# A change to a kernel

A Trainium2 kernel in raw Bass. Each change is traced through the code before it is run; then its result is given, and at the end why.

## The inputs

From the reference program:

~~~python
kernel_name = 'mk_seq_preln_d2_jaxref_r8_9b7748'
~~~

The reference program's inputs, by name, type and shape:

~~~text
L0_attn_x: float32 [1, 1024, 256]
L0_attn_Wq: float32 [256, 2048]
L0_attn_Wk: float32 [256, 2048]
L0_attn_Wv: float32 [256, 2048]
L0_attn_Wo: float32 [2048, 256]
L0_attn_betas: float32 [1, 16, 1, 128]
L0_ffn_gate_w: float32 [16, 256]
L0_ffn_w_gate_up: float32 [16, 256, 352]
L0_ffn_w_down: float32 [16, 176, 256]
L0_ffn_shared_gate_up: float32 [256, 704]
L0_ffn_shared_down: float32 [352, 256]
L1_attn_W_Q: float32 [256, 256]
L1_attn_W_K: float32 [256, 256]
L1_attn_W_V: float32 [256, 256]
L1_ffn_router_w: float32 [8, 256]
L1_ffn_gate_w: float32 [8, 176, 256]
L1_ffn_up_w: float32 [8, 176, 256]
L1_ffn_down_w: float32 [8, 256, 176]
~~~

## The kernel

This version passes the check below. Parts that the changes do not touch are left out, as marked.

~~~python
from contextlib import ExitStack
import concourse.bass as bass
from concourse import mybir
F32 = mybir.dt.float32
F32R = mybir.dt.float32r
BF16 = mybir.dt.bfloat16
ALU = mybir.AluOpType
ACT = mybir.ActivationFunctionType
AX = mybir.AxisListType
P = 128
T = 1024
D = 256
NT = T // P
KD = D // P
HALF = T // 2
TPH = NT // 2
EPS = 1e-5
H, DK, SEG = 16, 128, 64
# ... lines 19 to 31 left out
class Norm:
# ... lines 33 to 50 left out
    def invert(self, pool, n, half):
        tiles = slice(half * TPH, (half + 1) * TPH)
# ... lines 53 to 55 left out
    def statistics(self, dve, n, half, loaded=None):
        tiles = range(half * TPH, (half + 1) * TPH)
# ... lines 58 to 64 left out
        dve.wait_ge(self.mean_var_done, NT * n + (half + 1) * TPH)
        at = slice(half * TPH, (half + 1) * TPH)
        dve.tensor_scalar(self.var_eps[:, at], self.mean_var[:, at, 1], EPS, None, ALU.add)\
           .then_inc(self.var_eps_done, 1)
    def normalise(self, dve, n, half):
        dve.wait_ge(self.rstd_done, 2 * n + half + 1)
        for j in range(half * TPH, (half + 1) * TPH):
            dve.tensor_scalar(self.xn[n][:, j, :], self.x[:, j, :], self.mean_var[:, j, 0:1],
                              self.rstd[:, j:j + 1], ALU.subtract, ALU.mult).then_inc(self.xn_done, 1)
    def turn(self, pe, n, half, banks):
        for k in range(KD):
            b = KD * half + k
            pe.wait_ge(self.xn_done, NT * n + (half + 1) * TPH)
            for t in range(TPH):
                last = pe.transpose(banks[b][:, t * P:(t + 1) * P],
                                    self.xn[n][:, half * TPH + t, k * P:(k + 1) * P], self.ident[:, :])
# ... lines 81 to 107 left out
class ExpertTiles:
    def __init__(self, experts, weights, shared):
# ... lines 110 to 112 left out
        self.before = [("shared", j, min(P, SHARED - j * P)) for j in range(-(-SHARED // P))] if shared else []
        self.before += [("expert", j, P) for j in range(self.peeled)]
        self.turns = (n_tiles - self.peeled) // 2
        nb = len(self.before)
        self.par_of = [(q - nb) % 2 for q in range(nb)]
    def load(self, sp, stage, tile, loaded):
        kind, j, rows = tile
        w = self.weights
        if kind == "shared":
            gate = w["shared_gate_up"][:, j * P:j * P + rows]
            up = w["shared_gate_up"][:, SHARED + j * P:SHARED + j * P + rows]
            down = w["shared_down"][j * P:j * P + rows, :]
# ... lines 125 to 127 left out
        for i, src in ((0, gate), (1, up)):
            dst = stage[:, i, :].rearrange("p (k n) -> p k n", k=KD)[:, :, 0:rows]
            sp.dma_start(dst, src.rearrange("(k p) n -> p k n", p=P)).then_inc(loaded, 16)
        sp.dma_start(stage[0:rows, 2, :], down).then_inc(loaded, 16)
    def load_first(self, sp, carried):
        for q in range(2):
            self.load(sp, carried.tiles[self.par_of[q]], self.before[q], carried.tile_loaded[q])
def split3(pe, out, stationary, moving, first, last, **kw):
    (sh, sl), (mh, ml) = stationary, moving
    pe.matmul(out, sh, mh, start=first, stop=False, **kw)
    pe.matmul(out, sh, ml, start=False, stop=False, **kw)
    return pe.matmul(out, sl, mh, start=False, stop=last, **kw)
def delta_attention(nc, outer, norm, carried, x, ident, ident_ready, scratch, x_in, Wq, Wk, Wv, Wo, betas, mask_in,
                    place_in, next_tiles):
    with ExitStack() as ctx:
# ... lines 143 to 148 left out
        A = [bank(f"ahead{i}") for i in range(2)]
# ... lines 150 to 155 left out
        w_staged = norm.xn[1][:, 0:TPH, :].rearrange("p t d -> p (t d)").rearrange("p (k n) -> p k n", k=KD)
        probs = norm.xn[1][:, TPH:NT, :].rearrange("p t d -> p (t d)").rearrange("p (t c) -> p t c", c=P)
# ... lines 158 to 166 left out
        sk = [sb(f"sigma_k{i}", [P, HALF]) for i in range(2)]
        skt = sb("sigma_k_tokens", [P, HQ, NT, DK])
        v = sb("v", [P, NT, HQ * DK])
        read = sb("memory_reading", [P, 2, HQ, TPH, DK])
        att = sb("attT", [P, 2, HQ, HALF])
        mz = [sb(f"memory_copy{g}", [P, GROUP, MC]) for g in range(2)]
        nr = [sb(f"denominators{g}", [P, GROUP]) for g in range(2)]
        dl = [[sb(f"minus_delta{g}{par}", [P, GROUP, MC]) for par in range(2)] for g in range(2)]
        sm = sb("scores", [P, NT, SEG])
        mx, ssum, rs = sb("score_max", [P, NT]), sb("exp_sum", [P, NT]), sb("exp_sum_inverse", [P, NT])
        y_out, y_in = sb("out_rows", [P, D]), carried.y_in
        place = kT[:, 0, 0:HALF].rearrange("p (t c) -> p t c", c=P)
        at_start = [v[:, TPH + 2 * i:TPH + 2 * i + 2, :] for i in range(2)]
        x_space = x[:, :, :].rearrange("p t d -> p (t d)")
        e = [x_space[:, i * HALF:(i + 1) * HALF] for i in range(2)]
        pTs = [x_space[:, (2 + i) * HALF:(3 + i) * HALF] for i in range(2)]
        x_loaded, mask_loaded, beta_loaded = [sem(f"x_loaded{i}") for i in range(NT // 2)], sem("mask_loaded"), sem("beta_loaded")
        w_loaded, wo_loaded = sem("w_loaded"), sem("wo_loaded")
        start_loaded = [sem(f"start_loaded{i}") for i in range(2)]
        consts_set, beta_exp, beta_step, beta_q_set = (
            sem("consts_set"), sem("beta_exp"), sem("beta_step"), sem("beta_q_set"))
        high_done, low_done = sem("w_high_done"), sem("w_split_done")
        proj_ready, qk_copied, exp_capped, sigma_ready = (
            sem("proj_ready"), sem("qk_copied"), sem("exp_capped"), sem("sigma_ready"))
        sk_ready = sem("sigma_k_in_order")
        v_copied, skt_ready, skt_copied = sem("v_copied"), sem("sigma_k_turned"), sem("sigma_k_copied")
        upd_ready = [sem(f"memory_updated{g}") for g in range(2)]
        mem_copied = [sem(f"memory_copied{g}") for g in range(2)]
        kq_ready = [sem(f"readings_ready{g}") for g in range(2)]
        nr_ready = [sem(f"denominators_ready{g}") for g in range(2)]
        dl_ready = [sem(f"delta_ready{g}") for g in range(2)]
        read_ready = [sem(f"reading_scaled{g}") for g in range(2)]
        sc_ready, masked, max_ready, shifted, exp_ready = (
            sem("scores_ready"), sem("scores_masked"), sem("max_ready"), sem("scores_shifted"), sem("exp_ready"))
        sum_ready, inv_ready, p_ready = sem("exp_sum_ready"), sem("exp_sum_inverted"), sem("probs_ready")
        pT_ready, pTs_ready, bt_ready, bt_copied = (
            sem("probsT_ready"), sem("probsT_copied"), sem("local_ready"), sem("local_copied"))
        at_ready, att_ready, wo_ready, y_copied = (
            sem("readingT_ready"), sem("attT_ready"), sem("out_ready"), sem("out_copied"))
        y_stored, x_added, place_loaded, placed = (
            sem("out_stored"), sem("x_added"), sem("place_loaded"), sem("out_placed"))
        y_loaded, x_reloaded = ([sem(f"{n}{i}") for i in range(2)] for n in ("out_loaded", "x_reloaded"))
        norm.xn[0] = att[:, 0, :, :].rearrange("p h t -> p (h t)").rearrange("p (t d) -> p t d", d=D)
        norm_banks = [*A, *L]
        STAGES, STEPS = 2 * NQ, NSEG // 2
        early = SEG - SEG // NQ
        AHEAD_AT = {u: [("project", u)] for u in range(7)}
        AHEAD_AT |= {7: [("project", 7), ("turn", 0)], 8: [("turn", 1), ("project", 8)],
                     9: [("turn", 2), ("project", 9)], 10: [("turn", 3), ("project", 10)], 11: [("project", 11)]}
        AT_START = [("project", u) for u in range(9)] + [
            ("turn", 0), ("project", 9), ("turn", 1), ("project", 10), ("turn", 2), ("project", 11), ("turn", 3)]
# ... lines 218 to 223 stand in the diff
            turn(0, True, False)
            with engine.Fori(0, NQ - 2) as i:
                turn(i + 1, False, False)
            turn(NQ - 1, False, True)
        def w_cols(w, turn):
            return w[:, bass.ts(turn, HQ * DK)].rearrange("(k p) n -> p k n", p=P)
        with nc.Block() as block:
            @block.sync
            def _(sp):
                x_tiles = x_in.rearrange("a (t p) n -> p (a t) n", p=P)
                for t in range(0, NT, 2):
                    sp.dma_start(x[:, t:t + 2, :], x_tiles[:, t:t + 2, :]).then_inc(x_loaded[t // 2], 16)
                sp.dma_start(w_staged[:, :, :], w_cols(Wq, 0)).then_inc(w_loaded, 16)
                sp.dma_start(mask[:, :], mask_in).then_inc(mask_loaded, 16)
                sp.dma_start(beta_t[:, :], betas).then_inc(beta_loaded, 16)
                def load_weights(w, turn, splits):
                    sp.wait_ge(low_done, splits)
                    sp.dma_start(w_staged[:, :, :], w_cols(w, turn)).then_inc(w_loaded, 16)
                def store_out(it, half, n):
                    tokens = scratch.rearrange("(b s q h m) d -> b s q h m d", b=2, s=STEPS, h=HQ, m=4)
                    sp.wait_ge(y_copied, n + 1)
                    for h in range(HQ):
                        sp.dma_start(tokens[half, :, bass.ds(it, 1), h, :, :],
                                     y_out[32 * h:32 * h + 32, :]).then_inc(y_stored, 16)
                for i, w in enumerate((Wk, Wv)):
                    sp.dma_start(at_start[i][:, :, :], w_cols(w, 0)).then_inc(start_loaded[i], 16)
                sp.dma_start(wo[:, :, :], Wo.rearrange("(i p) n -> p i n", p=P)).then_inc(wo_loaded, 16)
                load_weights(Wq, 0, 1)
                load_weights(Wk, 0, 4)
                def turn(it, first, last):
                    load_weights(Wv, it, 6 * it + 5)
                    if not first:
                        store_out(it - 1, 0, 2 * it - 2)
                    if not last:
                        load_weights(Wq, it + 1, 6 * it + 6)
                        load_weights(Wk, it + 1, 6 * it + 7)
                        load_weights(Wv, it + 1, 6 * it + 8)
                    if not first:
                        store_out(it - 1, 1, 2 * it - 1)
                    if not last:
                        load_weights(Wq, it + 1, 6 * it + 9)
                        load_weights(Wk, it + 1, 6 * it + 10)
                all_turns(sp, turn)
                sp.wait_ge(sigma_ready, 8 * STAGES)
                sp.dma_start(x[:, 0:TPH, :], x_tiles[:, 0:TPH, :]).then_inc(x_reloaded[0], 16)
                sp.wait_ge(sc_ready, 2 * STAGES)
                sp.dma_start(place[:, :, :], place_in).then_inc(place_loaded, 16)
                sp.wait_ge(y_stored, 64 * (STAGES - 2))
                of_segment = scratch.rearrange("(b t par r) d -> b par r t d", b=2, t=TPH, par=2)
                for par in range(2):
                    sp.dma_start(y_in[1][par * SEG:par * SEG + early, :, :], of_segment[1, par, 0:early, :, :])\
# ... lines 275 to 277 left out
                sp.dma_start(x[:, TPH:NT, :], x_tiles[:, TPH:NT, :]).then_inc(x_reloaded[1], 16)
                store_out(NQ - 1, 0, STAGES - 2)
                sp.wait_ge(y_stored, 64 * (STAGES - 1))
                sp.dma_start(y_in[0], scratch.rearrange("(t p) d -> p t d", p=P)[:, 0:TPH, :]).then_inc(y_loaded[0], 16)
            @block.gpsimd
            def _(pool):
# ... lines 284 to 292 left out
                def split(i, n, start=None, first=False):
# ... lines 294 to 296 left out
                    else:
                        pool.wait_ge(w_loaded, 16 if first else 16 * n - 32)
# ... lines 299 to 303 left out
                def set_constants():
                    for g in range(2):
                        for par in range(2):
                            rows = slice(par * SEG, (par + 1) * SEG)
# ... lines 308 to 310 left out
                            pool.memset(dl[g][par][rows, :, DK:MC], -1.0).then_inc(consts_set, 1)
# ... lines 312 to 317 left out
                def probabilities(n, before=True):
                    pool.wait_ge(inv_ready, n + 1)
                    if before:
                        pool.wait_ge(pT_ready, 2 * n)
                    for par in range(2):
                        rows = slice(par * SEG, (par + 1) * SEG)
                        pool.tensor_tensor(probs[rows, :, par * SEG:(par + 1) * SEG], sm[rows, :, :],
                                           rs[rows, :].unsqueeze(2).to_broadcast([SEG, NT, SEG]), ALU.mult)\
                            .then_inc(p_ready, 1)
                def stage(n, first=False, value_weights=True, key_weights=True):
# ... lines 328 to 337 left out
                    probabilities(2 * n, not first)
# ... lines 339 to 362 left out
            def _(pe):
# ... lines 364 to 373 left out
                def project(n, half, u, free=None, at_start=None):
# ... lines 375 to 387 left out
                    for k in range(KD):
                        if u < 8:
                            i, h = u // 4, u % 4
                            cols = slice(half * HALF, (half + 1) * HALF)
# ... lines 392 to 394 left out
                        else:
                            j = half * TPH + u - 8
# ... lines 397 to 399 left out
                def turn_sigma_k(n, half, h, at_start=None):
# ... lines 401 to 408 left out
                    for t in range(TPH):
# ... lines 410 to 429 left out
                def scores(n, half, pp):
                    for s in range(STEPS):
                        for hh in range(GROUP):
                            h, pair, par = GROUP * pp + hh, s // 2, s % 2
                            seg = slice((half * STEPS + s) * SEG, (half * STEPS + s + 1) * SEG)
                            at = (hh * TPH + pair) * SEG
                            last = pe.matmul(L[0][par * SEG:(par + 1) * SEG, at:at + SEG], qT[:, h, seg], kT[:, h, seg],
                                             start=True, stop=True)
                    last.then_inc(sc_ready, 1)
                def turn_probs(n, pp, hh):
                    for t in range(TPH):
                        last = pe.transpose(L[hh][:, t * P:(t + 1) * P], probs[:, hh * TPH + t, :], ident[:, :])
                    last.then_inc(pT_ready, 1)
                def local(n, half, pp, hh):
                    h = GROUP * pp + hh
                    pe.wait_ge(pTs_ready, 4 * n + h + 1)
                    for t in range(TPH):
                        last = pe.matmul(L[hh][:, t * P:(t + 1) * P], v[:, half * TPH + t, h * DK:(h + 1) * DK],
                                         pTs[hh][:, t * P:(t + 1) * P], start=True, stop=True)
                    last.then_inc(bt_ready, 1)
                def turn_reading(half, h):
                    for t in range(TPH):
                        last = pe.transpose(L[READINGS_BANK[h]][:, t * P:(t + 1) * P], read[:, half, h, t, :], ident[:, :])
                    last.then_inc(at_ready, 1)
                def project_out(half, part):
                    rows = att[:, half, :, :].rearrange("p h t -> p (h t)")
                    for i in part:
                        last = pe.matmul(A[1][:, 0:D], rows[:, i::H], wo[:, i, :], start=(i == 0), stop=(i == H - 1))
                        if i == H - 1:
                            last.then_inc(wo_ready, 1)
                def slot(it, half, m, first, last):
                    n = 2 * it + half
                    ahead, behind = not (last and half), not (first and not half)
                    if m == 0:
                        if behind:
                            pe.wait_ge(bt_copied, 4 * n - 1)
                        scores(n, half, 0)
                    if m == 6:
                        if behind:
                            pe.wait_ge(att_ready, 4 * n - 1)
                        pe.wait_ge(masked, 2 * n + 1)
                        scores(n, half, 1)
                    if behind and m in READINGS_AT:
                        h = READINGS_AT[m]
                        if h == 0:
                            pe.wait_ge(bt_copied, 4 * n)
                            for g in range(2):
                                pe.wait_ge(read_ready[g], STEPS * n)
                        elif h == 2:
                            pe.wait_ge(masked, 2 * n + 1)
                        else:
                            pe.wait_ge(att_ready, 4 * n - 4 + (h + 1) // 2)
                        turn_reading(1 - half, h)
                    if m == 8:
                        pe.wait_ge(p_ready, 4 * n + 2)
                        pe.wait_ge(masked, 2 * n + 2)
                        turn_probs(n, 0, 0)
                        if behind:
                            pe.wait_ge(att_ready, 4 * n)
                        turn_probs(n, 0, 1)
                    if m == 12:
                        pe.wait_ge(p_ready, 4 * n + 4)
                        for hh in range(2):
                            pe.wait_ge(bt_copied, 4 * n + hh + 1)
                            turn_probs(n, 1, hh)
                    if m in (10, 14):
                        for hh in range(2):
                            local(n, half, (m - 10) // 4, hh)
                    if ahead:
                        for what, u in AHEAD_AT.get(m, ()):
                            if what == "turn":
                                turn_sigma_k(n + 1, 1 - half, u)
                                continue
                            free = None
                            if u == 0:
                                free = v_copied, 4 * n + 4
# ... lines 506 to 519 stand in the diff
                        pe.wait_ge(sigma_ready, 8 * n + 8)
                        pe.wait_ge(skt_copied, 4 * n + 4)
                        for at in range(STEPS):
                            s = half * STEPS + at
                            read_memory(it, 0, s)
                            if s:
                                update_memory(it, 1, s - 1)
                            else:
                                seed(1)
                            slot(it, half, 2 * at, first, last)
                            read_memory(it, 1, s)
                            if s < NSEG - 1:
                                update_memory(it, 0, s)
                            elif not last:
                                seed(0)
                            slot(it, half, 2 * at + 1, first, last)
                norm.wait_split(pe, 0, 0)
                for i, (what, u) in enumerate(AT_START):
                    if i == 2:
                        norm.wait_split(pe, 0, 1)
                    if i >= 4:
                        wait_copied(*AT_START[i - 4])
                    if what == "turn":
                        turn_sigma_k(0, 0, u, norm_banks[i % 4])
                    else:
                        project(0, 0, u, None, norm_banks[i % 4])
                wait_copied("project", 11)
                pe.wait_ge(consts_set, 12)
                seed(0)
                pe.wait_ge(wo_loaded, 16)
                all_turns(pe, turn)
                n = STAGES
                for h in range(HQ):
                    if h == 0:
                        pe.wait_ge(bt_copied, 4 * n)
                        for g in range(2):
                            pe.wait_ge(read_ready[g], STEPS * n)
                    elif h != 2:
                        pe.wait_ge(att_ready, 4 * n - 4 + (h + 1) // 2)
                    turn_reading(1, h)
                pe.wait_ge(att_ready, 4 * n)
                pe.wait_ge(y_copied, n - 1)
                project_out(1, range(H))
                pe.wait_ge(place_loaded, 16)
                pe.wait_ge(y_copied, STAGES)
                for t in range(TPH):
                    last = pe.matmul(L[t // 2][:, t % 2 * D:(t % 2 + 1) * D], place[:, t, :], y_out[:, :],
                                     start=True, stop=True)
                    if t % 2:
                        last.then_inc(placed, 1)
            @block.scalar
            def _(act):
# ... lines 572 to 575 left out
                def copy_projection(n, half, u, at_start=None):
# ... lines 577 to 584 left out
                    else:
                        act.activation(v[:, half * TPH + u - 8, :], bank[:, :], ACT.Copy).then_inc(v_copied, 1)
                def copy_sigma_k(n, half, h, at_start=None):
                    bank = A[SIGMA_K_BANK[h]] if at_start is None else at_start
                    act.wait_ge(skt_ready, 4 * n + h + 1)
                    act.activation(skt[:, h, half * TPH:(half + 1) * TPH, :],
                                   bank[:, :].rearrange("p (t c) -> p t c", t=TPH), ACT.Copy)\
# ... lines 592 to 596 left out
                def scale_reading(it, g, s):
                    half, pair, par = s // STEPS, s % STEPS // 2, s % 2
                    rows = slice(SEG, P) if par == 0 else slice(0, SEG)
                    act.wait_ge(nr_ready[g], 16 * it + s + 1)
                    for hh in range(GROUP):
                        last = act.activation(read[rows, half, GROUP * g + hh, pair, :],
                                              KQ[g][rows, hh * MC:hh * MC + DK], ACT.Copy, scale=nr[g][rows, hh:hh + 1])
# ... lines 604 to 617 left out
                def copy_out(n, first=False):
                    if not first:
# ... lines 620 to 627 left out
                def slot(it, half, m, first, last):
                    n = 2 * it + half
                    if m == 0 and not first:
# ... lines 631 to 639 left out
                def turn(it, first, last):
                    for half in range(2):
                        for at in range(STEPS):
                            s = half * STEPS + at
                            copy_ahead(it, half, 2 * at, last)
                            copy_memory(it, 1, s)
                            scale_reading(it, 0, s)
                            slot(it, half, 2 * at, first, last)
                            copy_ahead(it, half, 2 * at + 1, last)
# ... lines 649 to 653 left out
                            slot(it, half, 2 * at + 1, first, last)
# ... lines 655 to 661 left out
            def _(dve):
# ... lines 663 to 676 left out
                def sigma(n, half, u):
# ... lines 678 to 688 left out
                    for par in range(2):
                        block_at = 1 + par if i == 0 else 3 * par
                        out = sqk[:, h, half * TPH:(half + 1) * TPH, block_at, :]
# ... lines 692 to 697 left out
                def step(it, g, s):
                    pair, par = s // 2, s % 2
                    rows = slice(par * SEG, (par + 1) * SEG)
# ... lines 701 to 706 left out
                    for hh in range(GROUP):
                        h = GROUP * g + hh
                        last = dve.scalar_tensor_tensor(
                            out=dl[g][par][rows, hh, 0:DK], in0=KQ[g][rows, hh * MC:hh * MC + DK],
                            scalar=nr[g][rows, hh:hh + 1], in1=v[rows, pair, h * DK:(h + 1) * DK],
                            op0=ALU.mult, op1=ALU.subtract)
                    last.then_inc(dl_ready[g], 1)
                def mask_scores(n, before):
                    if before:
# ... lines 716 to 741 left out
                def slot(it, half, m, first, last):
                    n = 2 * it + half
                    ahead, behind = not (last and half), not (first and not half)
                    if ahead:
# ... lines 746 to 748 left out
                    if behind and m - 1 in READINGS_AT:
                        add_reading(n - 1, 1 - half, READINGS_AT[m - 1])
                    if m in (1, 7):
                        mask_scores(2 * n + m // 7, behind or m == 7)
# ... lines 753 to 756 left out
                def turn(it, first, last):
                    for half in range(2):
                        dve.wait_ge(v_copied, 8 * it + 4 * half + 4)
                        for at in range(STEPS):
                            for g in range(2):
                                step(it, g, half * STEPS + at)
                                slot(it, half, 2 * at + g, first, last)
# ... lines 764 to 774 left out
                dve.tensor_tensor(x[:, 0:TPH, :], x[:, 0:TPH, :], y_in[0], ALU.add).then_inc(x_added, 1)
# ... lines 776 to 779 left out
                for par in range(2):
                    rows = slice(par * SEG, par * SEG + early)
                    dve.tensor_tensor(x[rows, TPH:NT, :], x[rows, TPH:NT, :], y_in[1][rows, :, :], ALU.add)\
# ... lines 783 to 785 left out
                for b in range(2):
                    dve.wait_ge(placed, b + 1)
                    at = slice(TPH + 2 * b, TPH + 2 * b + 2)
                    dve.tensor_tensor(x[:, at, :], x[:, at, :], L[b][:, :].rearrange("p (t d) -> p t d", d=D), ALU.add)
def experts_layer(nc, outer, norm, carried, x, ident, ident_ready, tag, experts, w, tiles, next_w=None, out=None):
    with ExitStack() as ctx:
# ... lines 792 to 798 left out
        shared, before, peeled, turns, par_of = tiles.shared, tiles.before, tiles.peeled, tiles.turns, tiles.par_of
        nb = len(before)
# ... lines 801 to 811 left out
        buf_of = par_of[:]
        if shared:
            buf_of[2] = 2
        w_high = [sb(f"w_high{i}", [P, 3, D], F32R) for i in range(3)]
        w_low = [sb(f"w_low{i}", [P, 3, D], F32R) for i in range(3)]
        ones = sb("ones", [P, 1])
        router = sb("router", [P, KD, E])
        router_high, router_low = sb("router_high", [P, KD, E], F32R), sb("router_low", [P, KD, E], F32R)
        rank = sb("rank", [P, E])
        spread32, spread = sb("spread32", [P, E * INTER]), sb("spread", [P, E * INTER], BF16)
        logitsT = sb("logitsT", [E, T])
        s, s2, comb = sb("route", [P, NT, E]), sb("route2", [P, NT, E]), sb("combine", [P, NT, E])
        eq = sb("equal", [P, NT, E])
        best = [sb(f"best{i}", [P, NT, E]) for i in range(2)]
        m = [sb(f"max{i}", [P, NT]) for i in range(4)]
        second_less_best, best_share = sb("second_less_best", [P, NT]), sb("best_share", [P, NT])
        c_part, c_rest = [sb(f"c_part{i}", [P, NT, E], BF16) for i in range(2)], sb("c_rest", [P, NT, E])
        parts = sb("combine_parts", [P, NT, P])
        combT = sb("combT", [P, T], BF16)
        sg = [sb(f"silu{i}", [P, HALF]) for i in range(2)]
        ht = [sb(f"hidden{i}", [P, HALF]) for i in range(2)]
        h_high = [sb(f"h_high{i}", [P, HALF], F32R) for i in range(2)]
        h_low = [sb(f"h_low{i}", [P, HALF], F32R) for i in range(2)]
        loaded = [sem("tiles_loaded0"), sem("tiles_loaded1")]
        high_done, split_done, pool_step = sem("high_done"), sem("tile_split"), sem("pool_step")
        router_loaded, rank_loaded, spread_loaded = sem("router_loaded"), sem("rank_loaded"), sem("spread_loaded")
        router_split, spread_ready = sem("router_split"), sem("spread_ready")
        lT_ready, lT_copied, l_ready = sem("logitsT_ready"), sem("logitsT_copied"), sem("logits_ready")
        route = sem("route_step")
        to_exp, exp_done, comb_ready = sem("route_to_exp"), sem("route_exp"), sem("combine_ready")
        cT_ready, combT_ready = sem("combineT_ready"), sem("combine_parts")
        g_ready, u_ready, c_ready, silu_done = (
            sem("gate_ready"), sem("up_ready"), sem("weights_ready"), sem("silu_done"))
        h1_done, h_done, hh_done, hl_done = sem("gated"), sem("weighted"), sem("h_high_done"), sem("h_low_done")
        down_done, added, stored = sem("down_done"), sem("added"), sem("stored")
        N = 1 if shared else 3
        with nc.Block() as block:
            @block.sync
            def _(sp):
                sp.dma_start(router[:, :, :], w["router"].rearrange("(k p) e -> p k e", p=P))\
                  .then_inc(router_loaded, 16)
                sp.dma_start(rank[:, :], w["rank"]).then_inc(rank_loaded, 16)
                sp.dma_start(spread32[:, :], w["spread"]).then_inc(spread_loaded, 16)
                if shared:
                    for i in range(3):
                        sp.dma_start(carried.retention_w[i], next_w[i].rearrange("(k p) n -> p k n", p=P))\
                          .then_inc(carried.retention_w_loaded[i], 16)
                for q in range(2, nb):
                    sp.wait_ge(split_done, q - 1)
                    tiles.load(sp, stage[par_of[q]], before[q], loaded[par_of[q]])
                with sp.Fori(0, turns) as i:
                    for a in range(2):
# ... lines 864 to 875 stand in the diff
                pool.wait_ge(pool_step, 1)
                def split(par, buf, n, first=False):
                    if not first:
                        pool.tensor_tensor(w_high[buf][:, :, :], stage[par][:, :, :],
                                           ones[:, 0:1].unsqueeze(2).to_broadcast([P, 3, D]), ALU.mult)\
                            .then_inc(high_done, 1)
                    pool.wait_ge(high_done, n)
                    pool.tensor_tensor(w_low[buf][:, :, :], stage[par][:, :, :], fr(w_high[buf][:, :, :]),
                                       ALU.subtract).then_inc(split_done, 1)
                def split_router():
                    pool.wait_ge(router_loaded, 16)
                    pool.tensor_tensor(router_high[:, :, :], router[:, :, :],
                                       ones[:, 0:1].unsqueeze(2).to_broadcast([P, KD, E]), ALU.mult)\
                        .then_inc(pool_step, 1)
                    pool.wait_ge(pool_step, 2)
                    pool.tensor_tensor(router_low[:, :, :], router[:, :, :], fr(router_high[:, :, :]),
                                       ALU.subtract).then_inc(router_split, 1)
                    pool.wait_ge(router_split, 1)
                    pool.memset(parts[:, :, :], 0.0).then_inc(pool_step, 1)
                    pool.wait_ge(pool_step, 3)
                def invert_second_half():
                    norm.invert(pool, N, 1)
                    pool.wait_ge(norm.rstd_done, 2 * N + 2)
                for q in range(2):
                    pool.wait_ge(carried.tile_loaded[q], 48 if shared else 96)
                    split(par_of[q], buf_of[q], q + 1, q == 0)
                    pool.wait_ge(split_done, q + 1)
                    if q == 0:
                        invert_second_half()
                        split_router()
                seen = [0, 0]
                for q in range(2, nb):
                    par = par_of[q]
                    seen[par] += 1
                    pool.wait_ge(loaded[par], 48 * seen[par])
                    used = [n for n in range(2 * nb) if order[n][0] < q and buf_of[order[n][0]] == buf_of[q]]
                    if used:
                        pool.wait_ge(down_done, max(used) + 1)
                    split(par, buf_of[q], q + 1)
                with pool.Fori(0, turns - 1) as i:
                    for a in range(2):
                        pool.wait_ge(loaded[a], 48 * i + 48 * par_count[a] + 48)
                        pool.wait_ge(down_done, 4 * i + 2 * (nb + a) - 2)
                        split(a, a, 2 * i + nb + a + 1)
                for a in range(2):
                    pool.wait_ge(loaded[a], 48 * (turns + par_count[a]))
                    if a == 0:
                        pool.wait_ge(down_done, 2 * total - 6)
                    pool.wait_ge(split_done, total - 2 + a)
                    split(a, closing_buf[a], total - 1 + a)
                if out is None:
                    norm.invert(pool, N + 1, 0)
            def rows_of(q):
                return before[q][2] if q < nb else P
            @block.tensor
            def _(pe):
                pe.wait_ge(ident_ready, 2)
                norm.turn(pe, N, 0, acc)
                norm.wait_split(pe, N, 0)
                def logits(half):
                    if half == 0:
                        pe.wait_ge(router_split, 1)
                    cols = slice(half * HALF, (half + 1) * HALF)
                    for k in range(KD):
                        last = split3(pe, (R, C)[half][0:E, :], (router_high[:, k, :], router_low[:, k, :]),
                                      (xh[:, k, cols], xl[:, k, cols]), k == 0, k == KD - 1)
                    last.then_inc(lT_ready, 1)
                def turn_logits():
                    pe.wait_ge(lT_copied, 2)
# ... lines 945 to 951 stand in the diff
                            if i == 0:
                                pe.wait_ge(silu_done, n)
                            else:
                                pe.wait_ge(h1_done, n)
                        for k in range(KD):
                            at = slice(k * P, k * P + rows)
# ... lines 958 to 963 stand in the diff
                    pe.matmul((C, R)[buf][:, :], spread[:, bass.ts(j, P)], combT[:, half * HALF:(half + 1) * HALF],
                              start=True, stop=True).then_inc(c_ready, 1)
                def down(n, half, buf, par, rows, first=False):
                    pe.wait_ge(hl_done, n + 1)
                    d = (w_high[par][0:rows, 2, :], w_low[par][0:rows, 2, :])
                    for t in range(TPH):
                        tok = slice(t * P, (t + 1) * P)
                        last = split3(pe, acc[2 * half + t // 2][:, t % 2 * D:(t % 2 + 1) * D],
                                      (h_high[buf][0:rows, tok], h_low[buf][0:rows, tok]), d,
                                      first and t % 2 == 0, True, skip_group_check=True)
                    last.then_inc(down_done, 1)
                def turn_combine():
                    pe.wait_ge(comb_ready, 1)
                    for half in range(2):
                        for t in range(TPH):
# ... lines 979 to 989 stand in the diff
                    down(n, half, n % 2, buf_of[q], before[q][2], q == 0)
# ... lines 991 to 1004 stand in the diff
                            peeled_weights(0)
                            for m in range(1, n + 1):
                                peeled_weights(m)
                                peeled_down(m - 1)
                            continue
                    if n > with_routing:
                        peeled_weights(n)
                    if n and (shared or n > with_routing):
                        peeled_down(n - 1)
                with pe.Fori(0, turns - 1) as i:
                    for a in range(2):
                        for half in range(2):
                            n = 4 * i + 2 * (nb + a) + half
                            if half == 0:
                                pe.wait_ge(split_done, 2 * i + nb + a + 1)
                            gate_up(n, half, a, P)
                            weights(n, 2 * i + peeled + a, half, half)
                            down(n - 1, 1 - half, 1 - half, a if half else 1 - a, P)
                for c, (a, half) in enumerate(closing):
                    n = 2 * total - 4 + c
                    pe.wait_ge(split_done, total - 1 + a)
                    gate_up(n, half, closing_buf[a], P)
                    weights(n, peeled + 2 * turns - 2 + a, half, n % 2)
                    if c:
                        down(n - 1, closing[c - 1][1], (n - 1) % 2, closing_buf[closing[c - 1][0]], P)
                    else:
                        down(n - 1, 1, 1, 1, P)
                down(2 * total - 1, 1, 1, closing_buf[1], P)
            @block.scalar
            def _(act):
                act.wait_ge(carried.tile_loaded[0], 48 if shared else 96)
                act.activation(w_high[buf_of[0]][:, :, :], stage[par_of[0]][:, :, :], ACT.Copy).then_inc(high_done, 1)
                norm.high(act, N, 0, acc)
                def logits():
                    for half in range(2):
                        act.wait_ge(lT_ready, half + 1)
                        act.activation(logitsT[:, half * HALF:(half + 1) * HALF], (R, C)[half][0:E, :], ACT.Copy)\
                           .then_inc(lT_copied, 1)
                def route_exp():
                    act.wait_ge(to_exp, 1)
                    if shared:
                        act.activation(s[:, :, :], s[:, :, :], ACT.Exp).then_inc(exp_done, 1)
                    else:
                        act.activation(best_share[:, :], second_less_best[:, :], ACT.Exp).then_inc(exp_done, 1)
                def copy_combine():
                    for half in range(2):
                        act.wait_ge(cT_ready, half + 1)
                        act.activation(combT[:, half * HALF:(half + 1) * HALF], (R, C)[half][:, :], ACT.Copy)\
                           .then_inc(combT_ready, 1)
                def silu(n, half, rows):
                    act.wait_ge(g_ready, n + 1)
                    act.activation(sg[half][0:rows, :], G[0:rows, :], ACT.Silu).then_inc(silu_done, 1)
                def high(n, half, rows, again=True, weighted=True):
# ... lines 1058 to 1063 left out
                    act.activation(h_high[half][0:rows, :], ht[half][0:rows, :], ACT.Copy).then_inc(hh_done, 1)
                for n in range(2 * nb):
# ... lines 1066 to 1071 left out
                    if n == (with_routing - 1 if shared else 0):
                        act.wait_ge(spread_loaded, 16)
                        act.activation(spread[:, :], spread32[:, :], ACT.Copy).then_inc(spread_ready, 1)
# ... lines 1075 to 1088 left out
            def _(dve):
                steps = [0]
                def step(ins):
                    steps[0] += 1
                    ins.then_inc(route, 1)
                    dve.wait_ge(route, steps[0])
# ... lines 1095 to 1123 left out
                def gate(n, half, rows):
                    dve.wait_ge(u_ready, n + 1)
                    dve.wait_ge(silu_done, n + 1)
                    dve.tensor_tensor(ht[half][0:rows, :], sg[half][0:rows, :], U[0:rows, :], ALU.mult)\
# ... lines 1128 to 1132 left out
                def low(n, half, rows):
                    dve.wait_ge(hh_done, n + 1)
                    dve.tensor_tensor(h_low[half][0:rows, :], ht[half][0:rows, :], fr(h_high[half][0:rows, :]),
                                      ALU.subtract).then_inc(hl_done, 1)
                def unit(n, half, rows, weighted):
                    gate(n, half, rows)
                    if weighted:
                        weigh(n, half)
                    low(n, half, rows)
# ... lines 1142 to 1182 left out
                for n in range(begun, 2 * nb):
                    unit(n, n % 2, rows_of(n // 2), before[n // 2][0] == "expert")
                def add_half(half):
                    dve.wait_ge(down_done, 2 * total - 2 + 2 * half)
                    for b in (2 * half, 2 * half + 1):
                        dve.tensor_tensor(x[:, 2 * b:2 * b + 2, :], x[:, 2 * b:2 * b + 2, :],
                                          acc[b][:, :].rearrange("p (t d) -> p t d", t=2), ALU.add).then_inc(added, 1)
                    dve.wait_ge(added, 2 * half + 2)
# ... lines 1191 to 1202 left out
def retention(nc, outer, norm, carried, x, ident, ident_ready, tables, decay_in, next_tiles):
    with ExitStack() as ctx:
# ... lines 1205 to 1227 left out
        s_ready, att_done, out_ready, added = sem("scores_ready"), sem("att_done"), sem("out_ready"), sem("added")
# ... lines 1229 to 1232 left out
        with nc.Block() as block:
# ... lines 1234 to 1265 left out
            def _(pe):
                pe.wait_ge(ident_ready, 2)
                norm.turn(pe, 2, 0, B[0:4])
                def project(u):
# ... lines 1270 to 1272 left out
                    cols = slice(half * HALF, (half + 1) * HALF)
# ... lines 1274 to 1293 left out
                def scores(i):
                    for n, (tile, c, w) in enumerate(chunks):
                        if tile != i:
                            continue
                        pe.wait_ge(qk_split, 3 + i // TPH)
# ... lines 1299 to 1344 left out
            def _(dve):
# ... lines 1346 to 1351 left out
                def products(u):
                    qk, half = units[u]
                    cols = slice(half * HALF, (half + 1) * HALF)
# ... lines 1355 to 1362 left out
                def low(u):
                    qk, half = units[u]
                    cols = slice(half * HALF, (half + 1) * HALF)
# ... lines 1366 to 1376 left out
                def decay_scores(i):
                    for n, (tile, c, w) in enumerate(chunks):
                        if tile == i:
                            dve.wait_ge(s_ready, n + 1)
                            at = c - i * P
                            dve.tensor_tensor(att[i][:, at:at + w], B[n % 4][:, 0:w], decay[:, at:at + w], ALU.mult)\
                               .then_inc(att_done, 1)
                def add_half(half):
                    for b in (2 * half, 2 * half + 1):
                        dve.wait_ge(out_ready, b + 1)
                        dve.tensor_tensor(x[:, 2 * b:2 * b + 2, :], x[:, 2 * b:2 * b + 2, :],
                                          B[4 + b][:, :].rearrange("p (t d) -> p t d", t=2), ALU.add).then_inc(added, 1)
                    dve.wait_ge(added, 2 * half + 2)
# ... lines 1390 to 1427 left out
def shape_constants(np):
# ... lines 1429 to 1432 left out
    place = np.zeros((P, TPH, P))
# ... lines 1434 to 1450 left out
def layouts(np, inputs):
# ... lines 1452 to 1457 left out
    gate_up = np.asarray(inputs["L0_ffn_w_gate_up"]).transpose(1, 0, 2)
    a["gate0"] = gate_up[:, :, :INTER].reshape(D, E0 * INTER)
    a["up0"] = gate_up[:, :, INTER:].reshape(D, E0 * INTER)
# ... lines 1461 to 1479 left out
~~~

## The check

Each version is built for the chip and then run in the instruction-level simulator with its race detector on. The run must end, and the outputs must be finite and agree with the reference within bounds. A version can fail by a data race, a semaphore race, a deadlock, NaN or inf, wrong values, a read of memory that it has not written, or a refusal by the build. The simulator fills memory that was never written with NaN and refuses most reads of bytes that still belong to an earlier tile.

## Change 1, to the kernel above

~~~diff
--- before.py
+++ after.py
@@ -218,6 +218,7 @@
         PROJECT_BANK = (0, 1, 0, 1, 0, 1, 0, 1, 0, 0, 0, 0)
         SIGMA_K_BANK = (0, 1, 1, 1)
         OUT_AT = {12: range(0, 3), 13: range(3, 8), 14: range(8, 10), 15: range(10, 16)}
+        LAST_OUT_AT = {7: range(0, 2), 9: range(2, 6), 11: range(6, 10), 13: range(10, 13), 15: range(13, 16)}
         READINGS_AT = {1: 0, 3: 1, 4: 2, 5: 3}
         READINGS_BANK = (1, 1, 0, 1)
         def all_turns(engine, turn):
@@ -506,14 +507,15 @@
                             elif u == 1:
                                 free = (skt_copied, 4 * n + 4) if first else (y_copied, n - 1)
                             project(n + 1, 1 - half, u, free)
-                    if behind and m in OUT_AT:
-                        if m == 12:
+                    out_at = OUT_AT if ahead else LAST_OUT_AT
+                    if behind and m in out_at:
+                        if m == min(out_at):
                             pe.wait_ge(att_ready, 4 * n)
                             if ahead:
                                 pe.wait_ge(skt_copied, 4 * n + 8)
                             else:
                                 pe.wait_ge(y_copied, n - 1)
-                        project_out(1 - half, OUT_AT[m])
+                        project_out(1 - half, out_at[m])
                 def turn(it, first, last):
                     for half in range(2):
                         n = 2 * it + half
@@ -864,12 +866,12 @@
                         sp.wait_ge(split_done, 2 * i + nb + a - 1)
                         tiles.load(sp, stage[a], ("expert", 2 * i + peeled + a, P), loaded[a])
                 if out is not None:
-                    for half in range(2):
-                        at = slice(half * TPH, (half + 1) * TPH)
-                        sp.wait_ge(added, 2 * half + 2)
+                    for b in range(4):
+                        at = slice(2 * b, 2 * b + 2)
+                        sp.wait_ge(added, b + 1)
                         sp.dma_start(out.rearrange("a (t p) n -> p (a t) n", p=P)[:, at, :], x[:, at, :])\
                           .then_inc(stored, 16)
-                    sp.wait_ge(stored, 32)
+                    sp.wait_ge(stored, 64)
             @block.gpsimd
             def _(pool):
                 pool.memset(ones[:, :], 1.0).then_inc(pool_step, 1)
@@ -945,7 +947,7 @@
                     for t in range(NT):
                         last = pe.transpose(R[:, t * E:(t + 1) * E], logitsT[:, t * P:(t + 1) * P], ident[0:E, 0:E])
                     last.then_inc(l_ready, 1)
-                def gate_up(n, half, par, rows, first=False):
+                def gate_up(n, half, par, rows, first=False, route=False):
                     cols = slice(half * HALF, (half + 1) * HALF)
                     for i, b in ((0, G), (1, U)):
                         if not first:
@@ -958,6 +960,8 @@
                             last = split3(pe, b[0:rows, :], (w_high[par][:, i, at], w_low[par][:, i, at]),
                                           (xh[:, k, cols], xl[:, k, cols]), k == 0, k == KD - 1)
                         last.then_inc((g_ready, u_ready)[i], 1)
+                        if route and i == 0:
+                            turn_logits()
                 def weights(n, j, half, buf, again=True):
                     if again:
                         pe.wait_ge(h_done, n - 1 - shared_units)
@@ -979,11 +983,11 @@
                             j = half * TPH + t
                             last = pe.transpose((R, C)[half][:, t * P:(t + 1) * P], parts[:, j, :], ident[:, :])
                         last.then_inc(cT_ready, 1)
-                    pe.wait_ge(combT_ready, 2)
-                    pe.wait_ge(spread_ready, 1)
                 def peeled_weights(n):
                     q, half = order[n]
                     if before[q][0] == "expert":
+                        pe.wait_ge(spread_ready, 1)
+                        pe.wait_ge(combT_ready, half + 1)
                         weights(n, before[q][1], half, n % 2, n - 2 >= shared_units)
                 def peeled_down(n):
                     q, half = order[n]
@@ -991,14 +995,12 @@
                 for n in range(2 * nb):
                     q, half = order[n]
                     pe.wait_ge(split_done, q + 1)
-                    gate_up(n, half, buf_of[q], before[q][2], n == 0)
+                    gate_up(n, half, buf_of[q], before[q][2], n == 0, n == 1)
                     if n == 0:
                         norm.turn(pe, N, 1, acc)
                         logits(0)
                         norm.wait_split(pe, N, 1)
                         logits(1)
-                    if n == 1:
-                        turn_logits()
                     if n == with_routing:
                         turn_combine()
                         if not shared:
~~~

### Trace

1. The diff, hunk by hunk.
   - `LAST_OUT_AT`: new slots 7, 9, 11, 13, 15 for the parts of `project_out`.
   - PE `slot`: picks `out_at` by `ahead`; waits `att_ready`, `y_copied`; bank `A[1]`, buffer `att`.
   - SP store: four stores of two token tiles each, semaphores `added` and `stored` (now 64).
   - `gate_up`: new `route` argument; `turn_logits()` runs between gate and up, touching bank `R`, `lT_copied`, `l_ready`.
   - `turn_combine` loses its waits on `combT_ready` 2 and `spread_ready` 1. `peeled_weights` gains `spread_ready` 1 and `combT_ready` `half + 1`; banks `R`, `C`, buffer `combT`.
   - The peeled loop passes `n == 1` as `route` and drops the separate `turn_logits()` call.

2. `LAST_OUT_AT` coverage: ranges 0-2, 2-6, 6-10, 10-13, 13-16 cover 0 to 15 once, in order. `start=(i == 0)` falls in slot 7; `stop` and `wo_ready` fall in slot 15, as with `OUT_AT`. The accumulation stays open over slots 7 to 15. Could anything else start a group in `A[1]` meanwhile? `ahead` is false there, so neither `project` nor `turn_sigma_k` runs. The remaining matmuls shown in `slot` go to `L`. The previous tenant of `A[1]` is `turn_sigma_k`, and the turn begins with `pe.wait_ge(skt_copied, 4 * n + 4)`. Closed.

3. Can the earlier wait at slot 7 hang? `att_ready` 4n needs all four readings of stage n-1. `turn_reading` for h=3 is issued in PE slot 5, and the DVE calls `add_reading` for h=3 at its slot 6 (`m - 1 in READINGS_AT`). That slot follows DVE `step(it, 0, s)`, whose readings come from `read_memory(it, 0, s)`, issued before PE slot 6. PE slot 7 is therefore behind everything it needs among the printed lines. `y_copied` n-1 is the count that `project` awaits at slot 1 of ordinary stages, and the ACT slot has its visible branch at `m == 0`. That branch's body is left out; nothing printed contradicts it. The data read, `att[:, 0]`, is complete at `att_ready` 4n.

4. Stores: DVE `add_half` runs b = 0, 1 then 2, 3, each `tensor_tensor` on `x[:, 2b:2b+2, :]` incrementing `added` by 1. The SP waits are 1, 2, 3, 4, against exactly the tiles `2b:2b+2`. The VectorE queue is strict FIFO by the Trainium skill's PSUM page, and the increment is attached to the producing instruction, so value b+1 means adds 0 to b are done. Four DMAs at 16 give 64, and the wait is for the full 64, so no partial count is read. Closed by `sp.wait_ge(stored, 64)`.

5. `turn_logits` inside `gate_up` for n=1. The gate group ends at k = KD-1 and `g_ready` is incremented before the call, so `last` there belongs to the gate matmul; `turn_logits` has its own `last`. It waits `lT_copied` 2, which requires ACT to have read both `R` and `C`, so overwriting `R` is safe. Could it hang, since up(1) now comes after it? ACT `logits()` needs `lT_ready` 2, issued in the n=0 pass. A hang would need ACT to place `logits()` after work that needs `u_ready` 2. The ACT loop's call order is left out, so this is not decided; silu(0) and silu(1) are both reachable without up(1). The later up(1) waits `h1_done` 1, which it awaited before as well.

6. `turn_combine`. Its transposes go to `(R, C)[half]`: half 0 to `R`, half 1 to `C`, with `cT_ready` 1 then 2. ACT `copy_combine` reads the same mapping: it waits `cT_ready` 1, copies `R` to `combT[:, 0:512]`, increments `combT_ready` to 1; then waits `cT_ready` 2, copies `C` to `combT[:, 512:1024]`, increments to 2. Formerly PE stopped at `combT_ready` 2, so both banks were drained. Now the first wait is only for `half + 1`.

7. For the operand, the new wait suffices: `weights` for half 0 reads `combT[:, 0:512]`, written once `combT_ready` is 1. `spread_ready` 1 is still awaited before `spread` is read. The remaining question is the output bank. `weights` writes `(C, R)[buf]`, the opposite order, and `peeled_weights` passes `buf = n % 2`. So buf 0 is `C`, and buf 1 is `R`.

8. Run the non-shared layer. At `n == with_routing`, after `turn_combine()`, the loop calls `peeled_weights(0)` at once. `order[0]` must have half 0: the n=0 `gate_up` runs before `norm.turn(pe, N, 1, acc)`, so only the first half's columns exist. `before[0][0]` is `"expert"` without shared tiles. The waits are `spread_ready` 1 and `combT_ready` 1. `again` is `n - 2 >= shared_units`, that is -2 against a count of units, hence false, so the `h_done` wait is skipped. Then `pe.matmul((C, R)[0])` writes all 512 columns of `C`.

9. Is the ACT read of `C` ordered before that matmul? It is the second activation of `copy_combine`, and its completion is what raises `combT_ready` to 2. PE waited only for 1, which marks the read of `R`. `cT_ready` orders PE before ACT, not the reverse. `spread_ready` comes from an ACT copy placed at n == 0 of that loop and says nothing about `C`. No other wait stands between `turn_combine()` and the matmul, so the ACT read and the PE write of `C` are unordered.

10. Timing makes it worse: on `combT_ready` 1, ACT goes straight to the copy of `C` while PE is released to write `C`. The Trainium skill's PSUM page says a TensorE write and a ScalarE read in one bank and quadrant at the same time raise a collision error and the colliding reads mostly return wrong data. If the matmul lands first, `combT` for the second half gets gate weights instead of combine rows.

11. The next unit, n=1, writes `R`. If it is half 1 it waits `combT_ready` 2; in any case `R` was drained at count 1, so that bank is safe. In the shared layer `peeled_weights(n)` runs only for `n > with_routing`, with a `gate_up` in between whose `silu_done` and `h1_done` waits may or may not cover the copy; the ACT order there is left out. The non-shared path alone settles the matter.

12. Weighing: the `LAST_OUT_AT` slots and the split stores close on printed waits; the `turn_logits` move carries an undecided but unlikely hang. The removal of `pe.wait_ge(combT_ready, 2)` leaves bank `C` written by PE while ACT may still be reading it, unordered on every schedule. The race detector is expected to report that before any comparison of values.

Verdict before the run: it fails with a data race (chance of passing: 4 in 100).

### Result

The version failed with a data race.

~~~text
PsumBankConflict: PSUM bank conflict (core 0): PE WRITE(weights_e0) and the earlier Activation READ(weights_e0) both use PSUM bank 6, partitions 0-31, and nothing orders them: the earlier instruction is Activation instruction #691 and engine PE is only synchronized with Activation instructions through #690.
Prior Instruction I-5736 : ACT Activation wait:S[combineT_ready_e0]>=2 out=[dt.bfloat16@combT_e0_set+512:[[1024, 128], [1, 512]]] in=[dt.float32@weights_e0_set:[[512, 128], [1, 512]], 0, 1, 0] func=ActivationFunctionType.Copy  update:S[combine_parts_e0]++1
Current Instruction I-5281 :  PE Matmult wait:S[combine_parts_e0]>=1 out=[dt.float32@weights_e0_set:[[512, 128], [1, 512]]] in=[dt.bfloat16@combT_e0_set:[[1024, 128], [1, 512]], dt.bfloat16@spread_e0_set:[[2816, 128], [1, 128]]] start_tensor_calc=True stop_tensor_calc=True tile_size=(128, 128) tile_position=(0, 0)  update:S[weights_ready_e0]++1
~~~

## Trying a fix

Step 9 found this fault: PE I-5281 waits `combine_parts_e0` >= 1 and writes bank 6 (`C`), which Activation #691 (I-5736) still reads; PE is synchronized only through #690. A repair must drain the first weights bank first, so the transposes and copies should use the order `(C, R)`.

~~~diff
--- before.py
+++ after.py
@@ -982,5 +982,5 @@
                         for t in range(TPH):
                             j = half * TPH + t
-                            last = pe.transpose((R, C)[half][:, t * P:(t + 1) * P], parts[:, j, :], ident[:, :])
+                            last = pe.transpose((C, R)[half][:, t * P:(t + 1) * P], parts[:, j, :], ident[:, :])
                         last.then_inc(cT_ready, 1)
                 def peeled_weights(n):
@@ -988,5 +988,5 @@
                     if before[q][0] == "expert":
                         pe.wait_ge(spread_ready, 1)
-                        pe.wait_ge(combT_ready, half + 1)
+                        pe.wait_ge(combT_ready, max(half, n % 2) + 1)
                         weights(n, before[q][1], half, n % 2, n - 2 >= shared_units)
                 def peeled_down(n):
@@ -1052,5 +1052,5 @@
                     for half in range(2):
                         act.wait_ge(cT_ready, half + 1)
-                        act.activation(combT[:, half * HALF:(half + 1) * HALF], (R, C)[half][:, :], ACT.Copy)\
+                        act.activation(combT[:, half * HALF:(half + 1) * HALF], (C, R)[half][:, :], ACT.Copy)\
                            .then_inc(combT_ready, 1)
                 def silu(n, half, rows):
~~~

Count 1 now means that `C` is drained and the first half of `combT` is written; count 2 covers `R` and the second half. `max(half, n % 2) + 1` covers operand and output bank whatever `order` holds. `turn_logits` and `comb_ready` should already free both banks for the swapped transposes. No count or space total changes. What remains is a second fault behind left-out lines, such as the ACT order around the moved `turn_logits` in the other layer. Chance of passing: 85 in 100.

The patched version passed the check.

The run confirms the patch in the simulator; it was not run on a chip. It cures the fault and keeps the narrowed wait, and `max` adds no order beyond operand and bank. No run tested the `max` hunk alone. "A repair must drain" is too strong: the removed wait for 2 also ordered the pair. The totals stay as the try says; the awaited value would rise from 1 to 2 only for a unit of half 0 with odd n.

## Why change 1 failed

The rule, from the message, is that a write and an earlier read of one PSUM bank and quadrant on two engines must be ordered. Before the change `pe.wait_ge(combT_ready, 2)` at the end of `turn_combine` gave that order for both banks.

A run on a chip could go wrong too (not run): the Trainium skill's PSUM page says overlapping accesses to one bank and quadrant raise `PSUM_COLLISION`, and colliding reads mostly return wrong data.

The trace in hindsight. The trace's forecast was right, and step 9 decided it, on the mapping set out in steps 6 to 8. Step 2 names the wrong previous tenant of `A[1]`: in the stage before the last, `project_out` runs there in slots 12 to 15 of `OUT_AT`, after `turn_sigma_k`. Its conclusion stands, because the kept `pe.wait_ge(y_copied, n - 1)` covers that output.

Step 3 rested partly on the left-out ACT branch at `m == 0`, and step 5 on the left-out order of ACT's calls. Step 8 walked the layer without shared tiles, but the message does not show that this is the layer tagged `e0`. By `48 if shared else 96` the layer with shared tiles is the earlier user of `carried.tile_loaded`, so `e0` may name that one, which step 11 left open. The narrowed wait is the same line in both layers. The patched version keeps the store split, `LAST_OUT_AT` and the moved `turn_logits`, and it passed, so the doubts of steps 3 and 5 are settled for the simulator.

To carry over. When a wait for all of several bank copies is narrowed to the one whose data the next matmul reads, check also which bank that matmul writes and whether its last reader is covered by the same count or by another wait.
